# A change to a kernel

A Trainium2 kernel in raw Bass. Each change is traced through the code before it is run; then its result is given, and at the end why.

## The inputs

From the reference program:

~~~python
kernel_name = 'mk_conv_attn_hybrid_d2_conv_nchw256_r2_8558f2'
~~~

The reference program's inputs, by name, type and shape:

~~~text
x: float32 [8, 128, 32, 32]
L0_conv_dw_w: float32 [128, 1, 3, 3]
L0_conv_dw_b: float32 [128]
L0_conv_om_w: float32 [216, 128]
L0_conv_om_b: float32 [216]
L0_conv_vp_w: float32 [128, 128]
L0_conv_vp_b: float32 [128]
L0_conv_op_w: float32 [128, 128]
L1_attn_Wq: float32 [128, 256]
L1_attn_bq: float32 [256]
L1_attn_Wk: float32 [128, 256]
L1_attn_bk: float32 [256]
L1_attn_Wv: float32 [128, 128]
L1_attn_bv: float32 [128]
L1_attn_Wo: float32 [128, 128]
L1_attn_bo: float32 [128]
L1_attn_rel_bias: float32 [8, 65]
L1_attn_ln1_g: float32 [128]
L1_attn_ln1_b: float32 [128]
L1_attn_W_lin: float32 [128, 128]
L1_attn_b_lin: float32 [128]
L1_attn_ln2_g: float32 [128]
L1_attn_ln2_b: float32 [128]
L1_ffn_Wr: float32 [128, 8]
L1_ffn_br: float32 [8]
L1_ffn_ln_g: float32 [8, 128]
L1_ffn_ln_b: float32 [8, 128]
L1_ffn_W1: float32 [8, 128, 512]
L1_ffn_b1: float32 [8, 512]
L1_ffn_W2: float32 [8, 512, 128]
L1_ffn_b2: float32 [8, 128]
~~~

## The kernel

This version passes the check below. Parts that the changes do not touch are left out, as marked.

~~~python
from contextlib import ExitStack
import concourse.bass as bass
from concourse import mybir
ALU = mybir.AluOpType
ACT = mybir.ActivationFunctionType
AX = mybir.AxisListType
F32 = mybir.dt.float32
I32 = mybir.dt.int32
BF16 = mybir.dt.bfloat16
U32 = mybir.dt.uint32
P = 128
IMAGES, SIDE = 8, 32
PIX = SIDE * SIDE
TOK = IMAGES * PIX
CH = 512
HALF = SIDE // 2
NCH = TOK // CH
TPC = CH // P
GROUPS, CG, K = 8, 16, 9
GK = GROUPS * K
WIN5 = 25
# ... lines 22 to 31 left out
BLOCKS = 2 * TOK // P + EXPERTS
# ... lines 33 to 38 left out
def sb(nc, st, name, shape, dt=F32):
    return st.enter_context(nc.sbuf_tensor(name, shape, dt))
def ps(nc, st, name, shape=(P, CH), dt=F32):
    return st.enter_context(nc.psum_tensor(name, list(shape), dt))
def sem(nc, st, name):
    return st.enter_context(nc.semaphore(name))
def front(nc, d, X, VP, OM, flag):
    with ExitStack() as st:
# ... lines 47 to 49 left out
        omT = sb(nc, st, "f_omT", [P, 3 * GK])
        omb = sb(nc, st, "f_omb", [P, 3 * GK])
# ... lines 52 to 99 left out
        with nc.Block() as block:
# ... lines 101 to 139 left out
            def _(dve):
                dve.wait_ge(w_in, 16 * 8)
                for k in range(PT):
                    dve.tensor_scalar(diag[k][:], ident[:], dww[:, k:k + 1], None, ALU.mult).then_inc(shaped, 1)
                dve.tensor_copy(dwbb[:], dwb[:].to_broadcast([P, P])).then_inc(shaped, 1)
# ... lines 145 to 155 left out
                dve.tensor_tensor(dev[:], mv[:, :, 0], p_stat[:, 0:8], ALU.subtract).then_inc(stat, 1)
                dve.tensor_copy(gmean[:], p_stat[:, 0:8]).then_inc(folded, 1)
                dve.wait_ge(stat, 2)
                dve.tensor_tensor(var[:], dev[:], dev[:], ALU.mult).then_inc(folded, 1)
# ... lines 160 to 164 left out
                dve.scalar_tensor_tensor(nb[:], gmean[:], -1.0, rs[:], ALU.mult, ALU.mult).then_inc(stat, 1)
                dve.wait_ge(biased, 1)
                dve.tensor_tensor(omb[:], omb[:], p_val[1][:, 0:3 * GK], ALU.add).then_inc(folded, 1)
                def taps(n, j):
# ... lines 169 to 171 left out
                    for k in range(PT, K):
                        for h in range(2):
# ... lines 174 to 179 left out
                                dve.wait_ge(tap_done, n * TD + 2 * (k - PT - 1) + h + 1)
                                before = out
                            dve.scalar_tensor_tensor(out, src, dww[:, k:k + 1], before, ALU.mult, ALU.add)\
                               .then_inc(tap_done, 1)
                def offsets(n, j):
                    for q in range(4):
                        dve.wait_ge(om_done, n * 4 + q + 1)
                        dve.tensor_tensor(
                            OM[:, bass.ds(n * 8 + 2 * q, 2), :],
                            p_om[q][:, 0:6 * GK].rearrange("p (t c) -> p t c", t=2),
                            omb[:].rearrange("p (t c) -> p t c", t=1).to_broadcast([P, 2, 3 * GK]),
                            ALU.add).then_inc(om_out, 1)
                    dve.wait_ge(om_out, n * 4 + 4)
                    dve.tensor_reduce(fmax[:, bass.ds(n, 1)], OM[:, bass.ds(n * 8, 8), 0:2 * GK],
                                      AX.XY, ALU.max, apply_absolute_value=True).then_inc(folded, 1)
                def image(n, j):
                    taps(n, j)
                    if not isinstance(n, int) or n:
                        offsets(n - 1, 1 - j)
                images(dve, image)
                offsets(IMAGES - 1, 1)
                dve.wait_ge(folded, 2 * IMAGES + 3)
                dve.tensor_reduce(fone[:], fmax[:], AX.X, ALU.max).then_inc(stat, 1)
                dve.wait_ge(avg, 3)
                dve.tensor_reduce(ftop[:], p_stat[0:1, 0:P], AX.X, ALU.max).then_inc(stat, 1)
                dve.wait_ge(stat, 7)
                dve.tensor_scalar(flag[:], ftop[:], 1.0, None, ALU.is_gt).then_inc(stat, 1)
            @block.tensor
            def _(pe):
                pe.wait_ge(w_in, 16 * 8)
                pe.wait_ge(shaped, PT + 1)
                pe.matmul(p_val[1][:, 0:3 * GK], dwbb[:], omT[:], start=True, stop=True).then_inc(biased, 1)
                pe.wait_ge(stat, 1)
                pe.matmul(p_stat[:, 0:8], g4[:], mv[:, :, 0], start=True, stop=True).then_inc(avg, 1)
                pe.wait_ge(stat, 3)
                pe.matmul(p_stat[:, 8:16], g4[:], var[:], start=True, stop=True).then_inc(avg, 1)
                pe.wait_ge(folded, IMAGES + 3)
                pe.wait_ge(rooted, 1)
                def offsets(n, j):
                    if not isinstance(n, int) or n:
                        pe.wait_ge(om_out, n * 4)
                    for q in range(4):
                        pe.wait_ge(tap_done, n * TD + (TD - 1 + q // 2))
                        for t in range(2):
                            last = pe.matmul(p_om[q][:, t * 3 * GK:(t + 1) * 3 * GK],
                                             omin[j][:, (2 * q + t) * P:(2 * q + t + 1) * P], omT[:],
                                             start=True, stop=True)
                        last.then_inc(om_done, 1)
                def image(n, j):
                    pe.wait_ge(normed, n + 1)
                    if not isinstance(n, int) or n:
                        pe.wait_ge(val_out, n * 2)
                    for h in range(2):
                        pe.matmul(p_val[h][:], vpT[:],
                                  xnp[j][:, 1 + h * HALF:1 + (h + 1) * HALF, 1:1 + SIDE],
                                  start=True, stop=True).then_inc(val_done, 1)
                    for h in range(2):
                        if not isinstance(n, int) or n:
                            pe.wait_ge(tap_done, n * TD - TD + h + 1)
                        for k in range(PT):
                            last = pe.matmul(p_dw[h][:], diag[k][:],
                                             xnp[j][:, k // 3 + h * HALF:k // 3 + (h + 1) * HALF,
                                                    k % 3:k % 3 + SIDE],
                                             start=(k == 0), stop=(k == PT - 1))
                        last.then_inc(dw_done, 1)
                    if not isinstance(n, int) or n:
                        offsets(n - 1, 1 - j)
                images(pe, image)
                offsets(IMAGES - 1, 1)
                pe.wait_ge(stat, 6)
                pe.transpose(p_stat[0:1, 0:P], fone[:], ident[:]).then_inc(avg, 1)
def sample_fast(nc, d, X, VP, OM):
    ROWS = 3 * GROUPS * 5
    pool_taps = (1, 5, 8, 12, 15, 19, 22)
    dve_taps = [t for t in range(WIN5) if t not in pool_taps]
    TAPS = dict(a=dve_taps[1::2], b=dve_taps[0::2], c=pool_taps)
    kind = {t: k for k in TAPS for t in TAPS[k]}
    NA, NBT, NC = (len(TAPS[k]) for k in "abc")
    ND = NA + NBT
    LAGS = dict(a=4, c=7)
# ... lines 260 to 265 stand in the diff
        opT = sb(nc, st, "s_opT", [P, P])
        zero = sb(nc, st, "s_zero", [P, 1])
# ... lines 268 to 274 stand in the diff
        prod_b = [sb(nc, st, f"s_pb{i}", [P, CH]) for i in range(3)]
        prod_c = [sb(nc, st, f"s_pc{i}", [P, CH]) for i in range(2)]
        wide = [sb(nc, st, f"s_wide{i}", [P, CH]) for i in range(2)]
        acc = [sb(nc, st, f"s_acc{j}", [P, CH]) for j in range(2)]
        NB = 4
# ... lines 280 to 286 stand in the diff
            return p_bc[bank_of["turn", r]][:].bitcast(BF16).rearrange("p (q w) -> p q w", q=2)
        w_in = sem(nc, st, "s_w_in")
        zeroed = sem(nc, st, "s_zeroed")
        cast = sem(nc, st, "s_cast")
# ... lines 291 to 296 stand in the diff
        mid = sem(nc, st, "s_mid")
        low = sem(nc, st, "s_low")
        turned = sem(nc, st, "s_turned")
        stored = sem(nc, st, "s_stored")
        bc = sem(nc, st, "s_bc")
        mul = sem(nc, st, "s_mul")
        widened = sem(nc, st, "s_widened")
        mul_c = sem(nc, st, "s_mul_c")
        summed = sem(nc, st, "s_summed")
        sum_a = sem(nc, st, "s_sum_a")
# ... lines 307 to 313 stand in the diff
            chunk(0, 0, 0)
            chunk(1, 1, 0)
            with eng.Fori(1, IMAGES - 1) as n:
                chunk(n * 2, 0, n)
                chunk(n * 2 + 1, 1, n)
            chunk(NCH - 2, 0, IMAGES - 1)
            chunk(NCH - 1, 1, IMAGES - 1)
        def window(n, h, t):
            y, x = t // 5, t % 5
            return VP[:, bass.ds(n, 1), h * HALF + y:h * HALF + y + HALF, x:x + SIDE] \
                .rearrange("p o a b -> p (o a) b")
        with nc.Block() as block:
            @block.sync
            def _(sp):
                sp.dma_start(prod_a[0][:, 0:P], d["c_ident"]).then_inc(w_in, 16)
                sp.dma_start(opT[:], d["op_wT"]).then_inc(w_in, 16)
                sp.dma_start(PR[0:ROWS].rearrange("p a b t k -> p (a b t k)")[:, 0:5 * P],
                             d["c_select"].rearrange("r b c -> r (b c)")).then_inc(w_in, 16)
            @block.gpsimd
            def _(pool):
                nc.gpsimd.memset(zero[:], 0.0).then_inc(zeroed, 1)
                def chunk(c, j, n):
                    for t in range(WIN5):
                        if kind[t] == "b" and t != TAPS["b"][0]:
                            b = TAPS["b"].index(t)
                            pool.wait_ge(mul, c * ND + dve_taps.index(t) + 1)
                            if b == 1:
                                if not known(c) or c >= 2:
                                    pool.wait_ge(outp, c - 1)
                                before = prod_b[0][:]
                            else:
                                pool.wait_ge(summed, c * (NBT - 1) + b - 1)
                                before = acc[j][:]
                            nc.gpsimd.tensor_tensor(acc[j][:], before, prod_b[b % 3][:], ALU.add)\
                              .then_inc(summed, 1)
                        if kind[t] == "c":
                            i = TAPS["c"].index(t)
                            k = (j * NC + i) % 2
                            pool.wait_ge(widened, c * NC + i + 1)
                            if not known(c) or c * NC + i >= 2:
                                pool.wait_ge(sum_c, c * NC + i - 1)
                            nc.gpsimd.tensor_tensor(
                                prod_c[k][:].rearrange("p (a b) -> p a b", a=HALF),
                                wide[k][:].rearrange("p (a b) -> p a b", a=HALF),
                                window(n, j, t), ALU.mult).then_inc(mul_c, 1)
                chunks(pool, chunk)
            @block.scalar
            def _(act):
                act.wait_ge(w_in, 48)
                act.wait_ge(zeroed, 1)
                act.activation(ident[:], prod_a[0][:, 0:P], ACT.Copy)\
                   .then_inc(cast, 1)
                act.activation(sel[:].rearrange("p b c -> p (b c)"),
                               PR[0:ROWS].rearrange("p a b t k -> p (a b t k)")[:, 0:5 * P], ACT.Copy)\
                   .then_inc(cast, 1)
                def factors(c):
                    off = OM[:, bass.ds(c * TPC, TPC), 0:2 * GK].rearrange("p t (a k) -> p a t k", a=2)
                    if not known(c) or c:
                        act.wait_ge(step, c * STEPS)
                    act.activation(fac[:, :, 1], off, ACT.Abs).then_inc(sized, 1)
                    act.activation(fac[:, :, 0], off, ACT.Relu, scale=-1.0)
# ... lines 375 to 395 stand in the diff
                        act.wait_ge(bc, (c - 1) * WIN5)
                    act.wait_ge(turned, c * 3 + r + 1)
                    q, w = 2 * r, min(2, 5 - 2 * r)
                    act.activation(AT[j][:, q:q + w], turns(r)[0:ROWS, 0:w], ACT.Copy).then_inc(stored, 1)
                def chunk(c, j, n):
                    for t in range(WIN5):
                        ahead = not known(c) or c + 1 < NCH
                        if ahead and t == 0:
                            take_high(c + 1)
                        if t == 2 and (not known(c) or c + 2 < NCH):
                            factors(c + 2)
                        if ahead and t == 5:
                            take_mid(c + 1)
                        if ahead and t in STORES:
                            store_rows(c + 1, 1 - j, STORES.index(t))
                        if kind[t] == "c":
                            i = TAPS["c"].index(t)
                            act.wait_ge(bc, c * WIN5 + t + 1)
                            if not known(c) or c * NC + i >= 2:
# ... lines 415 to 431 stand in the diff
                    if k == 0:
                        dve.wait_ge(sized, c * 2 + 2)
# ... lines 434 to 470 stand in the diff
                    if kind[t] == "a":
                        a = TAPS["a"].index(t)
                        out = prod_a[a % 3]
                        if not known(c) or c * NA + a >= 3:
                            dve.wait_ge(sum_a, c * NA + a - 2)
                    else:
                        b = TAPS["b"].index(t)
                        out = prod_b[b % 3]
                        if b >= 3:
                            dve.wait_ge(summed, c * (NBT - 1) + max(b - 3, 1))
                        elif not known(c) or c:
                            dve.wait_ge(summed, c * (NBT - 1) + b - 2)
                    dve.tensor_tensor(out[:].rearrange("p (a b) -> p a b", a=HALF),
                                      p_bc[bank_of["spread", t]][:].rearrange("p (a b) -> p a b", a=HALF),
                                      window(n, h, t), ALU.mult).then_inc(mul, 1)
                def residual(c, j):
                    dve.wait_ge(outp, c + 1)
                    cols = X[:, bass.ds(c * CH, CH)]
                    dve.tensor_tensor(cols, cols, p_out[j][:], ALU.add).then_inc(resid, 1)
                def chunk(c, j, n):
                    for t in range(WIN5):
                        if kind[t] != "c":
                            multiply(c, n, j, t)
                        if not known(c) or c + 1 < NCH:
                            if t == 1:
                                split_rest(c + 1)
                            if t == 5:
                                split_low(c + 1)
                        if (not known(c) or c + 2 < NCH) and 5 <= t < 5 + WEIGHT_STEPS:
                            weights(c + 2, t - 5)
                        if t == TAKE and (not known(c) or c):
                            residual(c - 1, 1 - j)
                dve.wait_ge(cast, 2)
                for k in range(WEIGHT_STEPS):
                    weights(0, k)
                split_rest(0)
                split_low(0)
                for k in range(WEIGHT_STEPS):
                    weights(1, k)
                chunks(dve, chunk)
                residual(NCH - 1, 1)
            @block.tensor
            def _(pe):
                pe.wait_ge(cast, 2)
                def free(c, place):
                    at, chunk = place - NB, c
                    if at < 0:
                        at, chunk = at + len(ORDER), c - 1
                        if known(c) and chunk < 0:
                            return
                    kind_, b = ORDER[at]
                    if kind_ == "turn":
                        if known(c) and chunk + 1 >= NCH:
                            free(chunk, at)
                        else:
                            pe.wait_ge(stored, (chunk + 1) * 3 + b + 1)
                    elif kind[b] == "c":
                        pe.wait_ge(widened, chunk * NC + TAPS["c"].index(b) + 1)
                    else:
                        pe.wait_ge(mul, chunk * ND + dve_taps.index(b) + 1)
                def turn(c, r):
                    if r == 0:
                        pe.wait_ge(low, c + 1)
                    if not known(c) or c:
                        free(c - 1, ORDER.index(("turn", r)))
                    for q in range(2 * r, min(2 * r + 2, 5)):
                        for t in range(TPC):
                            last = pe.transpose(turns(r)[0:ROWS, q % 2, t * P:(t + 1) * P],
                                                parts[:, t, q].rearrange("p a b -> p (a b)"), ident[:])
                    last.then_inc(turned, 1)
                def spread(c, j, t):
                    if t % 10 == 0:
                        pe.wait_ge(stored, 3 if known(c) and c == 0 else c * 3 + t // 10 + 1)
                    free(c, ORDER.index(("spread", t)))
                    pe.matmul(p_bc[bank_of["spread", t]][:], sel[:, t % 5, :], AT[j][:, t // 5, :],
                              start=True, stop=True).then_inc(bc, 1)
                def sum_up(c, j, t):
                    if kind[t] == "a":
                        a = TAPS["a"].index(t)
                        pe.wait_ge(mul, c * ND + dve_taps.index(t) + 1)
                        if a == 0 and (not known(c) or c >= 2):
# ... lines 552 to 554 left out
                    else:
                        i = TAPS["c"].index(t)
# ... lines 557 to 562 left out
                def sums_due(c, j, t):
                    for k in "ac":
                        b = t - LAGS[k]
                        if b < 0 and kind[b + WIN5] == k and (not known(c) or c):
                            sum_up(c - 1, 1 - j, b + WIN5)
                        if 0 <= b < WIN5 and kind[b] == k:
                            sum_up(c, j, b)
                def chunk(c, j, n):
                    for t in range(WIN5):
                        spread(c, j, t)
                        sums_due(c, j, t)
                        if t in ROUNDS and (not known(c) or c + 1 < NCH):
                            turn(c + 1, ROUNDS.index(t))
                        if t == CLOSE and (not known(c) or c):
# ... lines 577 to 580 left out
                for t in range(max(LAGS.values())):
                    for k in "ac":
                        b = t + WIN5 - LAGS[k]
                        if b < WIN5 and kind[b] == k:
                            sum_up(NCH - 1, 1, b)
                close(NCH - 1, 1)
def sample_general(nc, d, X, VP, OM, flag):
    TPI = PIX // P
    with ExitStack() as st:
# ... lines 590 to 593 left out
        kern = sb(nc, st, "g_kern", [P, 2, GK])
        pos = sb(nc, st, "g_pos", [P, 2, GK])
        W = [sb(nc, st, f"g_W{a}", [P, GK, SIDE]) for a in range(2)]
# ... lines 597 to 601 left out
        S = sb(nc, st, "g_S", [P, P])
# ... lines 603 to 611 left out
        step = sem(nc, st, "g_step")
# ... lines 613 to 624 left out
        with nc.Block() as block:
# ... lines 626 to 636 left out
            def _(dve):
                far = dve.value_load(flag[0:1, 0:1])
                with dve.If(far > 0):
                    dve.wait_ge(w_in, 16 * (IMAGES + 5))
                    with dve.Fori(0, IMAGES) as n:
# ... lines 642 to 645 left out
                        with dve.Fori(0, TPI) as t:
                            c = n * TPI + t
                            for a in range(2):
                                dve.scalar_tensor_tensor(
                                    pos[:, a], OM[:, bass.ds(c, 1), a * GK:(a + 1) * GK]
                                    .rearrange("p o k -> p (o k)"), pix[:, bass.ds(t, 1), a]
                                    , kern[:, a], ALU.add, ALU.add).then_inc(step, 1)
                            dve.wait_ge(step, c * 2 + 2)
                            for a in range(2):
                                dve.tensor_tensor(
                                    W[a][:], pos[:, a].rearrange("p (k o) -> p k o", o=1)
                                    .to_broadcast([P, GK, SIDE]),
                                    line[:].rearrange("p (o s) -> p o s", o=1).to_broadcast([P, GK, SIDE]),
                                    ALU.subtract).then_inc(dist, 1)
                            dve.wait_ge(tent, c * 2 + 2)
                            dve.tensor_tensor(
                                W[0][:], W[0][:], OM[:, bass.ds(c, 1), 2 * GK:3 * GK]
                                .rearrange("p o k -> p k o").to_broadcast([P, GK, SIDE]),
                                ALU.mult).then_inc(part, 1)
                            with dve.Fori(0, GROUPS) as g:
                                cg = c * GROUPS + g
                                dve.wait_ge(turned, cg * 2)
                                for k in range(K):
                                    wy = W[0][:, bass.ds(g * K + k, 1), :].rearrange("p o s -> p s o")\
                                        .to_broadcast([P, SIDE, SIDE])
                                    wx = W[1][:, bass.ds(g * K + k, 1), :].to_broadcast([P, SIDE, SIDE])
                                    dve.wait_ge(part, (c + 1) + cg * 17 + max(2 * k - 1, 0))
                                    out = AG[:].rearrange("p (a b) -> p a b", a=SIDE) if k == 0 else outer[:]
                                    dve.tensor_tensor(out, wy, wx, ALU.mult).then_inc(part, 1)
# ... lines 675 to 680 left out
                            dve.wait_ge(applied, c * GROUPS + GROUPS)
# ... lines 682 to 689 left out
            def _(act):
                far = act.value_load(flag[0:1, 0:1])
                with act.If(far > 0):
                    with act.Fori(0, IMAGES) as n:
                        for h in range(2):
                            act.wait_ge(vturn, n + 1)
                            act.activation(VT[:, h * 4:h * 4 + 4].rearrange("p m c -> p (m c)"), p_tr[h][:],
                                           ACT.Copy).then_inc(vout, 1)
                        with act.Fori(0, TPI) as t:
                            c = n * TPI + t
                            for a in range(2):
                                act.wait_ge(dist, c * 2 + a + 1)
                                act.activation(W[a][:], W[a][:], ACT.Abs).then_inc(moved, 1)
                                act.wait_ge(moved, c * (2 + 2 * GROUPS) + a + 1)
                                act.activation(W[a][:], W[a][:], ACT.Relu, bias=1.0, scale=-1.0)\
                                   .then_inc(tent, 1)
                            with act.Fori(0, GROUPS) as g:
                                cg = c * GROUPS + g
                                act.wait_ge(applied, cg)
                                for h in range(2):
                                    act.wait_ge(turned, cg * 2 + h + 1)
                                    act.activation(AGT[:, h * 4:h * 4 + 4].rearrange("p m c -> p (m c)"),
                                                   p_tr[h][:], ACT.Copy).then_inc(moved, 1)
                act.nop()
            @block.tensor
            def _(pe):
                far = pe.value_load(flag[0:1, 0:1])
                with pe.If(far > 0):
                    pe.wait_ge(w_in, 16 * (IMAGES + 5))
                    with pe.Fori(0, IMAGES) as n:
                        pe.wait_ge(image, n + 1)
                        pe.wait_ge(moved, n * (TPI * (2 + 2 * GROUPS)))
# ... lines 722 to 725 left out
                        with pe.Fori(0, TPI) as t:
                            c = n * TPI + t
                            with pe.Fori(0, GROUPS) as g:
                                cg = c * GROUPS + g
# ... lines 730 to 737 left out
                                pe.wait_ge(moved, c * (2 + 2 * GROUPS) + 2 + 2 * g + 2)
# ... lines 739 to 757 left out
def within(c):
    return not isinstance(c, int) or 0 <= c < NCH
# ... lines 760 to 767 left out
def token_norm(nc, d, X, XA, const):
    LAGS = 1
    with ExitStack() as st:
# ... lines 771 to 781 left out
        with nc.Block() as block:
# ... lines 783 to 792 left out
            def _(pe):
                pe.wait_ge(w_in, 48)
                def step(s, k, h):
# ... lines 796 to 804 left out
                skewed(pe, NCH, LAGS, step, 4, 4)
            @block.scalar
            def _(act):
                act.preload_act_table_set("natural_log_exp_and_others")
                act.wait_ge(cleared, 3)
                def step(s, k, h):
# ... lines 811 to 821 left out
                skewed(act, NCH, LAGS, step, 4, 4)
            @block.vector
            def _(dve):
                with dve.Fori(0, NCH // 4) as i:
                    for k in range(4):
# ... lines 827 to 829 left out
                        dve.tensor_tensor(XA[:, bass.ds(i * 2 + k // 2, 1), off:off + CH]
                                          .rearrange("p o w -> p (o w)"), p_c[k][:], sq[k][:],
                                          ALU.mult).then_inc(written, 1)
def attention(nc, d, XA, const):
# ... lines 834 to 842 left out
    with ExitStack() as st:
# ... lines 844 to 891 left out
        def plan(s):
            known = isinstance(s, int)
            ahead, keys, out = not known or s + 1 < NS, not known or s + 2 < NS, not known or s > 0
# ... lines 895 to 904 left out
        def numbered(s, unit=None):
# ... lines 906 to 910 left out
            elif isinstance(s, int) and s == 0:
# ... lines 912 to 939 left out
        with nc.Block() as block:
# ... lines 941 to 974 left out
            def _(pe):
                pe.wait_ge(w_in, 16 * NW)
                pe.wait_ge(cleared, 6)
                def product(item, number, bank, need, img=None):
# ... lines 979 to 988 left out
                    elif kind == "v":
# ... lines 990 to 1000 left out
                def scores(t, place, u, lead):
                    j, kj, hf = place % 2, (place // 2) % 2, place % 2
# ... lines 1003 to 1026 left out
                def mix(t, place, u):
                    j = place % 2
# ... lines 1029 to 1049 left out
                def body(s, place, n=None):
                    loop = n is not None
                    known = isinstance(s, int)
                    if loop:
                        img = dict(q=(n + (place % 2), (place + 1) % 2), k=(n + 1, place % 2))
                    for u in range(US):
                        t = s * US + u
                        if not known or t + 1 < NU:
                            nxt = (u + 1) // US
                            lead = None
                            if nxt:
                                _, dn, an = start(s)
                                lead = (an + 2, dn + (2 if not known or s + 2 < NS else 0))
                            scores(t + 1, (place + nxt) % 4, (u + 1) % US, lead)
                        if not known or t >= 2:
                            turn_out(t - 2, u)
                        due = numbered(s, u)
                        def make(x):
                            if loop:
                                product(*x, img=dict(img, ring=(place + 1) % 2))
# ... lines 1070 to 1076 left out
                        if not known or t >= 1:
                            if u == 1:
                                pe.wait_ge(dve_took, start(s)[1])
                            mix(t - 1, place if u else (place - 1) % 4, (u - 1) % US)
# ... lines 1081 to 1089 left out
            def _(act):
# ... lines 1091 to 1102 left out
                def copy_pt(t, u):
# ... lines 1104 to 1106 left out
                    act.activation(PT[u % 2][:, NT // 2:, :], p_t[0:QW, 1], ACT.Copy).then_inc(pt_act, 1)
                def copy_out(t, place, u):
                    act.wait_ge(oturned, t + 1)
                    act.activation(OT[place % 2][:, u * P:(u + 1) * P],
                                   p_o[:, HEADS * VW:HEADS * VW + P], ACT.Copy).then_inc(ostored, 1)
# ... lines 1112 to 1115 left out
                def body(s, place, n=None):
                    known = isinstance(s, int)
                    for u in range(US):
                        t = s * US + u
                        if not known or t >= 2:
                            copy_out(t - 2, place if u >= 2 else (place - 1) % 4, (u - 2) % US)
                        for x in numbered(s, u):
                            if x[0][1] == "q":
                                take(*x, (place + 1) % 2)
                        if not known or t + 1 < NU:
# ... lines 1126 to 1131 left out
            def _(dve):
# ... lines 1133 to 1137 left out
                def take(item, number, bank, need, ring, kj, kh, n, h):
# ... lines 1139 to 1144 left out
                    elif kind == "v":
                        dve.tensor_tensor(V[ring][:, m * UB:(m + 1) * UB, :, 0:DV],
                                          p_m[bank][0:QW].rearrange("p (b h w) -> p b h w", b=UB, h=HEADS),
                                          bv[0:QW].rearrange("p (o h w) -> p o h w", o=1, h=HEADS)
                                          .to_broadcast([QW, UB, HEADS, DV]), ALU.add).then_inc(dve_took, 1)
# ... lines 1150 to 1154 left out
                def soft(t, place, u):
                    which = 0 if (place % 2, u) == (0, 0) else 2 if (place % 2, u) == (1, US - 1) else 1
# ... lines 1157 to 1159 left out
                    dve.scalar_tensor_tensor(
                        E[u % 2][:].rearrange("p (r h) w -> p r (h w)", h=2),
                        p_s[:, :, 0:2 * QW], float(DK) ** -0.5,
                        bias[which][:].rearrange("p r h w -> p r (h w)"), ALU.mult, ALU.add)\
# ... lines 1164 to 1172 left out
                def scale(t, u):
# ... lines 1174 to 1179 left out
                    dve.tensor_tensor(O[u % 2][:].rearrange("p (h w) -> p h w", h=HEADS), po[:, :, 0:DV],
                                      rsum[:, u % 2, :].rearrange("p (h o) -> p h o", o=1)
                                      .to_broadcast([P, HEADS, DV]), ALU.mult).then_inc(scaled, 1)
# ... lines 1183 to 1189 left out
                def body(s, place, n=None):
                    known = isinstance(s, int)
                    n_ = s // 2 if known else n
                    for u in range(US):
                        t = s * US + u
                        if not known or t + 1 < NU:
                            soft(t + 1, (place + (u + 1) // US) % 4, (u + 1) % US)
                        for x in numbered(s, u):
                            if x[0][1] != "q":
                                take(*x, (place + 1) % 2, (place // 2 + 1) % 2, place % 2,
                                     n_ if place % 2 else n_ - 1, (place + 1) % 2)
                        copy_pt(t, u)
                        if not known or t >= 1:
                            scale(t - 1, u - 1)
                        if u == US - 1 and (not known or s + 2 < NS):
                            stage(s + 2, place % 2, n_ + 1, place % 2)
# ... lines 1206 to 1209 left out
def feed_forward(nc, d, X, XA, const):
    LAGS = 4
    with ExitStack() as st:
# ... lines 1213 to 1236 left out
        with nc.Block() as block:
# ... lines 1238 to 1242 left out
            def _(pe):
# ... lines 1244 to 1246 left out
                def step(s, k, h):
# ... lines 1248 to 1280 left out
                skewed(pe, NCH, LAGS, step, 2, LAGS + 2)
            @block.scalar
            def _(act):
# ... lines 1284 to 1295 left out
                def step(s, k, h):
# ... lines 1297 to 1312 left out
                skewed(act, NCH, LAGS, step, 2, LAGS + 2)
            @block.vector
            def _(dve):
# ... lines 1316 to 1318 left out
                def step(s, k, h):
                    c = s - 4
                    if within(c):
                        dve.wait_ge(inverted[1], c * 2 + 2)
                        dve.scalar_tensor_tensor(z[k][:], p_c2[k][:], g2, sq2[k][:], ALU.mult, ALU.mult)\
# ... lines 1324 to 1333 left out
                    if within(c):
# ... lines 1335 to 1337 left out
                        dve.scalar_tensor_tensor(xs[1 - k][:], p_c1[1 - k][:], g1, sq1[1 - k][:],
                                                 ALU.mult, ALU.mult).then_inc(scaled[0], 1)
                skewed(dve, NCH, LAGS, step, 2, LAGS + 2)
def dispatch(nc, d, X, const, ew, table, slots):
    NT = 2 * TPC
    GRP = IMAGES
    NR = 23
    with ExitStack() as st:
# ... lines 1346 to 1363 left out
        LT = sb(nc, st, "m_LT", [P, NT, EXPERTS])
# ... lines 1365 to 1415 left out
        with nc.Block() as block:
# ... lines 1417 to 1461 left out
            def _(pe):
                def front(g):
# ... lines 1464 to 1466 left out
                    for q in range(2):
                        for t in range(TPC):
                            last = pe.transpose(p_t[h][q][:, t * P:(t + 1) * P], tile(g, q * TPC + t), ident[:])
# ... lines 1470 to 1499 left out
            def _(act):
                act.preload_act_table_set("natural_log_exp_and_others")
                act.wait_ge(cleared, 6)
                for g in range(GRP):
# ... lines 1504 to 1511 left out
                    for c in range(2):
# ... lines 1513 to 1515 left out
                        for t in range(NT):
                            ins = act.activation(pay[c][h][:, t, 0:P],
                                                 p_t[h][t // TPC][:, t % TPC * P:(t % TPC + 1) * P], ACT.Identity,
                                                 bias=nb[h][:, t:t + 1], scale=inv[h][:, 1, t:t + 1])
                        ins.then_inc(paid, 1)
            @block.vector
            def _(dve):
# ... lines 1523 to 1525 left out
                def note(g):
                    h, n = g % 2, g * 3
                    for q in range(2):
                        dve.wait_ge(turned, g * 2 + q + 1)
                        for t in range(TPC):
                            ins = dve.bn_stats(stats[h][:, q * TPC + t, 0, :], p_t[h][q][:, t * P:(t + 1) * P])
                    ins.then_inc(noted, 1)
                    dve.wait_ge(noted, n + 1)
                    for t in range(NT):
                        ins = dve.bn_aggr(mv[h][:, t, :], stats[h][:, t, :, :])
                    ins.then_inc(noted, 1)
                    dve.wait_ge(noted, n + 2)
                    dve.tensor_scalar(spread[h][:, 0], mv[h][:, :, 1], EPS, None, ALU.add)
                    dve.tensor_scalar(spread[h][:, 1], mv[h][:, :, 1], 1.0 + EPS, EPS * EPS, ALU.mult, ALU.add)\
                       .then_inc(noted, 1)
                def choose(g):
                    h, r = g % 2, g * NR
                    dve.wait_ge(rooted, g + 1)
                    dve.scalar_tensor_tensor(nb[h][:], mv[h][:, :, 0], -1.0, inv[h][:, 1], ALU.mult, ALU.mult)\
                       .then_inc(shifted, 1)
                    dve.wait_ge(judged, g + 1)
                    dve.tensor_tensor(LT[:], p_r[h][:, 0:COUNTS].rearrange("p (t e) -> p t e", t=NT),
                                      inv[h][:, 0].rearrange("p (t o) -> p t o", o=1)
                                      .to_broadcast([P, NT, EXPERTS]), ALU.mult).then_inc(route, 1)
                    dve.wait_ge(route, r + 1)
                    dve.tensor_tensor(LT[:], LT[:], br[:].rearrange("p (o e) -> p o e", o=1)
                                      .to_broadcast([P, NT, EXPERTS]), ALU.add).then_inc(route, 1)
                    dve.wait_ge(route, r + 2)
                    for t in range(NT):
                        ins = dve.max(top[:, t, :], LT[:, t, :])
                    ins.then_inc(route, 1)
                    dve.wait_ge(route, r + 3)
                    dve.tensor_tensor(dif[:], top[:, :, 1], top[:, :, 0], ALU.subtract).then_inc(tops, 1)
                    for t in range(NT):
                        ins = dve.max_index(idx[:, t, :], top[:, t, :], LT[:, t, :])
                    ins.then_inc(route, 1)
# ... lines 1562 to 1564 left out
                    numb = num[:].rearrange("p (o e) -> p o e", o=1).to_broadcast([P, NT, EXPERTS])
                    for c in range(2):
                        dve.tensor_tensor(hot[:, c], numb, fidx[:, :, c:c + 1].to_broadcast([P, NT, EXPERTS]),
# ... lines 1568 to 1570 left out
                def place_rows(g):
# ... lines 1572 to 1588 left out
                    dve.tensor_tensor(at[:], src[:], cnt[:, 1], ALU.subtract).then_inc(route, 1)
                    dve.tensor_tensor(base_row[:], total[:], region[:], ALU.add).then_inc(route, 1)
                    dve.wait_ge(route, r + 16)
                    dve.tensor_tensor(at[:], at[:], base_row[:].rearrange("p (o e) -> p o e", o=1)
                                      .to_broadcast([P, NT, EXPERTS]), ALU.add).then_inc(route, 1)
# ... lines 1594 to 1596 left out
                    for c in range(2):
                        dve.wait_ge(route, r + 19 + 2 * c)
                        dve.tensor_tensor(wpos[:], at[:], hot[:, c], ALU.mult).then_inc(route, 1)
# ... lines 1600 to 1607 left out
                    dve.tensor_tensor(pay[1][h][:, :, P + 1:P + 2], sm[:].rearrange("p (t o) -> p t o", o=1),
                                      ex[:].rearrange("p (t o) -> p t o", o=1), ALU.mult).then_inc(labelled, 1)
# ... lines 1610 to 1626 left out
                dve.tensor_scalar(rtab[:], blk[:], float(P), None, ALU.mult).then_inc(route, 1)
                dve.wait_ge(route, base + 6)
                dve.tensor_scalar(nblk[:, 2, :], nblk[:, 0, :], -float(P), float(REGION), ALU.mult, ALU.add)
# ... lines 1630 to 1635 left out
                for e in range(EXPERTS):
# ... lines 1637 to 1640 left out
                    dve.scalar_tensor_tensor(rtab[:], past[:], nblk[:, 2, e:e + 1], rtab[:], ALU.mult, ALU.add)\
# ... lines 1642 to 1648 left out
                for e in range(EXPERTS):
                    dve.tensor_scalar(ew.w1[:, e, :], ew.w1[:, e, :], ew.lng[:, e:e + 1], None, ALU.mult)\
# ... lines 1651 to 1662 left out
def experts(nc, const, ew, table, slots, picks):
    with ExitStack() as st:
# ... lines 1665 to 1686 left out
        with nc.Block() as block:
# ... lines 1688 to 1716 left out
            def _(pe):
# ... lines 1718 to 1737 left out
                def step(s, j, i, lo=0, hi=BLOCKS):
# ... lines 1739 to 1743 left out
                for s in range(NBX):
                    step(s, s, 0)
                with pe.Fori(1, BLOCKS // NBX) as i:
                    for j in range(NBX):
                        step(i * NBX + j, j, i)
                for s in range(BLOCKS, BLOCKS + 2):
                    step(s, s % NBX, 0, hi=0)
            @block.scalar
            def _(act):
                def scale_out(b, j):
                    act.wait_ge(biased, b + 1)
                    act.activation(yw[j][:], yb[j][:], ACT.Copy, scale=rows[j][:, P + 1:P + 2])\
                       .then_inc(weighted, 1)
                def gelus(b, j):
                    e = act.value_load(table[0:1, 1, bass.ds(b, 1)], min_val=0, max_val=EXPERTS - 1)
                    act.wait_ge(up, b + 1)
                    for q in range(HC):
                        ins = act.activation(hT[j % 2][:, q, :], p_h[j % 2][:, q * P:(q + 1) * P], ACT.Gelu,
                                             bias=b1[:, bass.ds(e, 1), q:q + 1].rearrange("p o h -> p (o h)"))
                    ins.then_inc(gelu, 1)
                def step(s, j):
# ... lines 1765 to 1768 left out
                for s in range(NBX):
                    step(s, s)
                with act.Fori(1, BLOCKS // NBX) as i:
                    for j in range(NBX):
                        step(i * NBX + j, j)
                for s in range(BLOCKS, BLOCKS + 2):
                    step(s, s % NBX)
            @block.vector
            def _(dve):
# ... lines 1778 to 1791 left out
                def step(s, j):
# ... lines 1793 to 1795 left out
                for s in range(NBX):
                    step(s, s)
                with dve.Fori(1, BLOCKS // NBX) as i:
                    for j in range(NBX):
                        step(i * NBX + j, j)
                for s in range(BLOCKS, BLOCKS + 2):
                    step(s, s % NBX)
def combine(nc, const, ew, X, picks, out):
    NB = 3
    with ExitStack() as st:
        y = [[sb(nc, st, f"c_y{c}{j}", [P, TPC, P]) for j in range(NB)] for c in range(2)]
# ... lines 1807 to 1812 left out
        with nc.Block() as block:
            @block.sync
            def _(sp):
                for c in range(NCH):
# ... lines 1817 to 1823 left out
            def _(dve):
                for c in range(NCH + 1):
                    if c < NCH:
# ... lines 1827 to 1837 left out
            def _(pe):
                for c in range(NCH):
# ... lines 1840 to 1843 left out
                    for t in range(TPC):
# ... lines 1845 to 1847 left out
            def _(act):
                for c in range(NCH):
# ... lines 1850 to 1852 left out
                for j in range(NB):
                    act.wait_ge(stored[j], base + 16 * len(range(j, NCH, NB)))
def program(nc, d, out, dbg=None):
    with ExitStack() as st:
        X = sb(nc, st, "X", [P, TOK])
        with ExitStack() as st1:
            VP = sb(nc, st1, "VP", [P, IMAGES, PAD5, PAD5])
            OM = sb(nc, st1, "OM", [P, TOK // P, 3 * GK])
# ... lines 1861 to 1867 left out
        with ExitStack() as st1:
# ... lines 1869 to 1879 left out
            if dbg: dbg("mid", dict(X=X, table=table))
            experts(nc, const, ew, table, slots, picks)
            combine(nc, const, ew, X, picks, out)
def arrays_of(inp):
# ... lines 1884 to 1889 left out
    om = g("L0_conv_om_w").reshape(GROUPS, 3 * K, P)
    ob = g("L0_conv_om_b").reshape(GROUPS, 3 * K)
    parts = [slice(0, 2 * K, 2), slice(1, 2 * K, 2), slice(2 * K, 3 * K)]
    n["om_wT"] = np.ascontiguousarray(np.concatenate([om[:, s].reshape(GK, P) for s in parts]).T)
    n["om_b"] = np.concatenate([ob[:, s].reshape(GK) for s in parts])
# ... lines 1895 to 1899 left out
    sel = np.zeros((3, GROUPS, 5, 5, P), np.float32)
    for g_ in range(GROUPS):
        for b in range(5):
            sel[:, g_, b, b, g_ * CG:(g_ + 1) * CG] = 1
    n["c_select"] = sel.reshape(3 * GROUPS * 5, 5, P)
# ... lines 1905 to 1926 left out
    n["c_dest"] = (np.arange(TOK, dtype=np.int32).reshape(NCH // 2, 2 * TPC, P).transpose(2, 0, 1)[:, :, None]
# ... lines 1928 to 1935 left out
    point = np.tile(np.arange(K), GROUPS)
    kern = np.stack([point // 3 - 1, point % 3 - 1]).astype(np.float32)
    n["c_kernel"] = np.broadcast_to(kern, (P, 2, GK)).copy()
# ... lines 1939 to 1951 left out
~~~

## The check

Each version is built for the chip and then run in the instruction-level simulator with its race detector on. The run must end, and the outputs must be finite and agree with the reference within bounds. A version can fail by a data race, a semaphore race, a deadlock, NaN or inf, wrong values, a read of memory that it has not written, or a refusal by the build. The simulator fills memory that was never written with NaN and refuses most reads of bytes that still belong to an earlier tile.

## Change 1, to the kernel above

~~~diff
--- before.py
+++ after.py
@@ -260,6 +260,7 @@
     CLOSE, TAKE = 11, 14
     ROUNDS = (8, 12, 16)
     STORES = (10, 14, 18)
+    PLACES = (5, 6, 7, 8)
     with ExitStack() as st:
         ident = sb(nc, st, "s_ident", [P, P], BF16)
         sel = sb(nc, st, "s_sel", [ROWS, 5, P], BF16)
@@ -268,7 +269,7 @@
         MY = sb(nc, st, "s_MY", [P, 3, TPC, GK])
         PR = sb(nc, st, "s_PR", [P, 3, 3, TPC, GK])
         fac = sb(nc, st, "s_fac", [P, 2, 3, TPC, GK])
-        rest = sb(nc, st, "s_rest", [P, TPC, 5, GROUPS * 5])
+        rest = sb(nc, st, "s_rest", [P, 5, TPC, GROUPS * 5])
         parts = sb(nc, st, "s_parts", [P, TPC, 5, 3, GROUPS * 5], BF16)
         AT = [sb(nc, st, f"s_AT{j}", [ROWS, 5, CH], BF16) for j in range(2)]
         prod_a = [sb(nc, st, f"s_pa{i}", [P, CH]) for i in range(3)]
@@ -280,7 +281,10 @@
         ORDER = [x for u in range(WIN5) for x in [("spread", u)] + ([("turn", ROUNDS.index(u))] if u in ROUNDS else [])]
         bank_of = {x: i % NB for i, x in enumerate(ORDER)}
         p_A = ps(nc, st, "s_A", (P, 2 * CH))
-        A = p_A[:, 0:TPC * GROUPS * WIN5].rearrange("p (t g w) -> p t g w", t=TPC, g=GROUPS)
+        NA_ = TPC * GROUPS * WIN5
+        A = p_A[:, 0:NA_].rearrange("p (a u b) -> p a u b", a=5, b=5)
+        A_rows = p_A[:, 0:NA_].rearrange("p (a t w) -> p a t w", a=5, t=TPC)
+        cols_ = p_A[:, NA_:NA_ + 3 * GK].rearrange("p (q k) -> p q k", q=3)
         p_bc = [ps(nc, st, f"s_pbc{i}") for i in range(NB)]
         p_out = [ps(nc, st, f"s_pout{j}") for j in range(2)]
         def turns(r):
@@ -291,6 +295,7 @@
         cleared = sem(nc, st, "s_cleared")
         step = sem(nc, st, "s_step")
         sized = sem(nc, st, "s_sized")
+        placed = sem(nc, st, "s_placed")
         coef = sem(nc, st, "s_coef")
         high = sem(nc, st, "s_high")
         left = sem(nc, st, "s_left")
@@ -307,7 +312,7 @@
         sum_c = sem(nc, st, "s_sum_c")
         outp = sem(nc, st, "s_outp")
         resid = sem(nc, st, "s_resid")
-        STEPS = 2
+        STEPS = 1 + TPC
         def known(c):
             return isinstance(c, int)
         def chunks(eng, chunk):
@@ -375,21 +380,25 @@
                     act.activation(fac[:, :, 2], off, ACT.Relu)
                     act.wait_ge(sized, c * 2 + 1)
                     act.activation(fac[:, :, 1], fac[:, :, 1], ACT.Copy, scale=-1.0, bias=1.0).then_inc(sized, 1)
+                def place(c, t):
+                    if t:
+                        act.wait_ge(step, c * STEPS + t + 1)
+                    else:
+                        act.wait_ge(sized, c * 2 + 2)
+                    act.activation(cols_, fac[:, 1, :, t], ACT.Copy).then_inc(placed, 1)
                 def take_high(c):
                     act.wait_ge(coef, c * 9 + 9)
                     if not known(c) or c:
                         act.wait_ge(turned, c * 3)
-                    for t in range(TPC):
-                        act.activation(parts[:, t, :, 0].rearrange("p q (g b) -> p q g b", b=5),
-                                       A[:, t].rearrange("p g (q b) -> p q g b", b=5),
-                                       ACT.Copy).then_inc(high, 1)
+                    act.activation(parts[:, :, :, 0].rearrange("p t a w -> p a t w"), A_rows, ACT.Copy)\
+                       .then_inc(high, 1)
                 def clear():
-                    act.activation(p_A[:, 0:TPC * GROUPS * WIN5],
-                                   zero[:].to_broadcast([P, TPC * GROUPS * WIN5]), ACT.Copy)\
+                    act.activation(p_A[:, 0:NA_], zero[:].to_broadcast([P, NA_]), ACT.Copy)\
                        .then_inc(cleared, 1)
                 def take_mid(c):
-                    act.wait_ge(left, c * TPC + TPC)
-                    act.activation(parts[:, :, :, 1], rest[:], ACT.Copy).then_inc(mid, 1)
+                    act.wait_ge(left, c + 1)
+                    act.activation(parts[:, :, :, 1].rearrange("p t a w -> p a t w"), rest[:], ACT.Copy)\
+                       .then_inc(mid, 1)
                     clear()
                 def store_rows(c, j, r):
                     if r == 0 and (not known(c) or c >= 2):
@@ -415,17 +424,23 @@
                                 act.wait_ge(mul_c, c * NC + i - 1)
                             act.activation(wide[(j * NC + i) % 2][:], p_bc[bank_of["spread", t]][:], ACT.Copy)\
                                .then_inc(widened, 1)
+                        if t in PLACES and (not known(c) or c + 2 < NCH):
+                            place(c + 2, PLACES.index(t))
                 factors(0)
+                clear()
+                for b in range(TPC):
+                    place(0, b)
                 factors(1)
-                clear()
                 take_high(0)
                 take_mid(0)
+                place(1, 0)
                 for r in range(3):
                     store_rows(0, 0, r)
+                    place(1, r + 1)
                 chunks(act, chunk)
             @block.vector
             def _(dve):
-                WEIGHT_STEPS = 13
+                WEIGHT_STEPS = 1 + TPC + 9
                 def weights(c, k):
                     m = OM[:, bass.ds(c * TPC, TPC), 2 * GK:3 * GK]
                     b = c * STEPS
@@ -434,37 +449,35 @@
                         dve.tensor_tensor(MY[:], fac[:, 0],
                                           m.rearrange("p (o t) k -> p o t k", o=1).to_broadcast([P, 3, TPC, GK]),
                                           ALU.mult).then_inc(step, 1)
-                    elif k < 4:
+                    elif k < STEPS:
                         if k == 1:
                             dve.wait_ge(step, b + 1)
-                        q = k - 1
-                        ins = dve.tensor_tensor(
-                            PR[:, q].rearrange("p r t k -> p r (t k)"), MY[:].rearrange("p r t k -> p r (t k)"),
-                            fac[:, 1, q].rearrange("p (o t) k -> p o (t k)", o=1).to_broadcast([P, 3, TPC * GK]),
-                            ALU.mult)
-                        if q == 2:
-                            ins.then_inc(step, 1)
+                        s = k - 1
+                        dve.wait_ge(placed, c * TPC + s + 1)
+                        dve.tensor_tensor(
+                            PR[:, :, :, s],
+                            MY[:, :, s].rearrange("p (o r) k -> p o r k", o=1).to_broadcast([P, 3, 3, GK]),
+                            cols_.rearrange("p q (o k) -> p q o k", o=1).to_broadcast([P, 3, 3, GK]),
+                            ALU.mult).then_inc(step, 1)
                     else:
-                        i = k - 4
+                        i = k - STEPS
                         q, r = i // 3, i % 3
-                        v = A.rearrange("p t g (a b) -> p (t g) a b", a=5)[:, :, r:r + 3, q:q + 3]
-                        w = PR[:, q, r].rearrange("p t (g a b) -> p (t g) a b", a=3, b=3)
+                        v = A[:, r:r + 3, :, q:q + 3]
+                        w = PR[:, q, r].rearrange("p t k -> p (t k)").rearrange("p (u a b) -> p a u b", a=3, b=3)
                         if i:
                             dve.wait_ge(coef, c * 9 + i)
                         else:
-                            dve.wait_ge(step, b + 2)
+                            dve.wait_ge(step, b + STEPS)
                             dve.wait_ge(cleared, c + 1)
                         dve.tensor_tensor(v, v, w, ALU.add).then_inc(coef, 1)
                 def split_rest(c):
-                    dve.wait_ge(high, c * TPC + TPC)
-                    for t in range(TPC):
-                        dve.tensor_tensor(rest[:, t].rearrange("p q (g b) -> p q g b", b=5),
-                                          A[:, t].rearrange("p g (q b) -> p q g b", b=5),
-                                          parts[:, t, :, 0].rearrange("p q (g b) -> p q g b", b=5),
-                                          ALU.subtract).then_inc(left, 1)
+                    dve.wait_ge(high, c + 1)
+                    dve.tensor_tensor(rest[:], A_rows, parts[:, :, :, 0].rearrange("p t a w -> p a t w"),
+                                      ALU.subtract).then_inc(left, 1)
                 def split_low(c):
                     dve.wait_ge(mid, c + 1)
-                    dve.tensor_tensor(parts[:, :, :, 2], rest[:], parts[:, :, :, 1], ALU.subtract)\
+                    dve.tensor_tensor(parts[:, :, :, 2].rearrange("p t a w -> p a t w"), rest[:],
+                                      parts[:, :, :, 1].rearrange("p t a w -> p a t w"), ALU.subtract)\
                        .then_inc(low, 1)
                 def multiply(c, n, h, t):
                     dve.wait_ge(bc, c * WIN5 + t + 1)
~~~

### Trace

1. The hunks, in order.
 - `PLACES = (5, 6, 7, 8)`: the trips at which ScalarE runs the new copies.
 - `rest` changes from [P, TPC, 5, 40] to [P, 5, TPC, 40], the same size.
 - `A` becomes (a u b) over `p_A`; `A_rows` and `cols_` are new views of it.
 - New semaphore `placed`; `STEPS` goes from 2 to 1 + 4 = 5.
 - ScalarE: new `place`, single-instruction `take_high`, permuted `take_mid`, new prologue order.
 - VectorE: `WEIGHT_STEPS` goes from 13 to 14, products are made per token tile from `cols_`, `v`/`w` are reshaped, and `split_rest`/`split_low` are reshaped.

2. Bounds. NA_ = 4*8*25 = 800 and `cols_` is 800 to 800+216 = 1016, inside the 1024 columns of `p_A`. PSUM use stays 2 + 4 + 2 = 8 banks. `cols_` lies in the second bank of `p_A`, which also holds A columns 512 to 799. The bank is therefore shared between ScalarE writes and VectorE accesses.

3. Layout. `A` index = a*160 + u*5 + b with u = t*8+g. `A_rows` index = a*160 + t*40 + w with w = g*5+b. These are the same cell. The old code sent A[t, g, (q b)] to parts[t, q, 0, (g b)]. The new one sends A_rows[a, t, w] to `parts[:, :, :, 0]` permuted to a, t, w, the same destination. `rest` is read and written in the a, t, w order everywhere (`take_mid`, `split_rest`, `split_low`).

4. Products. `PR[:, :, :, s]` is [P, 3, 3, 72]. The first input is MY[r, s, k] repeated over q, the second `cols_`[q, k] repeated over r. So PR[q, r, s, k] = MY[r] * fac[1, q], the old product. `w` is PR[q, r] flattened to 288 = 32*3*3 and seen as a, u, b: [P, 3, 32, 3]. `v = A[:, r:r+3, :, q:q+3]` is [P, 3, 32, 3]. Row offset r and column offset q are unchanged. Last trip k = 13: i = 8, q = r = 2, slices 2:5, in range.

5. Legality. Every new operand has partition plus at most three free dims, as the old `v` had. The Trainium skill's PSUM page allows VectorE one tensor input from PSUM. The product takes only `cols_` from there, the accumulate takes only `v`, and `split_rest` only `A_rows`. Writes to PSUM are fp32. An instruction crossing from one bank into the next already occurs in the old 800-column clear.

6. Does `cols_` hold written data before its first read? `place(0, 0)` waits sized 2, which `factors(0)` itself reaches, writes all 216 columns and makes placed 1. VectorE with k = 1, s = 0 waits `placed >= 0*4+0+1`. The bytes are written under that name.

7. Can `place` overwrite columns still being read? `place(c, t)` for t >= 1 waits `step >= 5c+t+1`. Steps: k = 0 gives 5c+1, s = 0 gives 5c+2. So t = 1 waits for the s = 0 product, and t = 3 waits 5c+4, the s = 2 product. For t = 0 in the loop the order is `take_mid(c-1)` first, which waits left c, set by `split_rest(c-1)`. That stands behind high, coef and step of chunk c-1, so the s = 3 read has ended. ✓.

8. Is there a same-bank collision between ScalarE and VectorE? The rule is bank by quadrant, not address.
 - ScalarE touches `p_A` in `take_high` (after coef 9c+9), `clear` and `place`.
 - After `split_rest(c-1)` VectorE's next `p_A` access is the s = 0 product of chunk c, which waits placed 4c+1. That increment follows `clear` on ScalarE's strict FIFO.
 - While `place(c, t)` runs for t = 1 to 3, VectorE has finished product t-1 and waits for placed 4c+t+1. A VectorE instruction in flight beside it would be a multiply from `p_bc`, which is not in `p_A`.
 - k = 5 waits step 5c+5, behind all four placed counts, and `cleared >= c+1`. `take_high(c)` then waits for all nine coef counts.
 The two engines alternate on these banks.

9. Could `fac` be overwritten early? `factors(c)` waits `step >= 5c`, so all products of c-1 are complete and with them its four `place` reads. MY: `weights(c, 0)` waits sized 2c+2, behind that same step count. PR: rewriting for c follows `high` of c-1, which follows its nine coef counts.

10. Prologue by hand. ScalarE: factors(0); clear (cleared 1); place(0,0); place(0,1..3) wait step 2, 3, 4; factors(1) waits step 5; take_high(0) waits coef 9; take_mid(0) waits left 1, then mid 1 and cleared 2; place(1,0) waits sized 4, giving placed 5. VectorE: weights(0, 0..13), split_rest(0), split_low(0), weights(1, ...); its s = 0 waits placed 5. `store_rows(0,0,0)` waits turned 1, which needs low 1 from `split_low(0)`, already past. place(1,1) waits step 7, which VectorE gives without TensorE. After r = 2, placed is 8. No cycle.

11. Middle trip, chunk c. Does ScalarE's new wait on VectorE close a cycle through TensorE? VectorE at t = 5 does split_low(c+1) (mid from ScalarE t = 5) and k = 0. At t = 6 it multiplies tap 6 and k = 1 needs ScalarE's `place` at t = 5. ScalarE t = 8 first widens tap 8, needing bc of tap 8. TensorE's spread(8) needs the bank of tap 4, a VectorE multiply already passed. Then place(c+2, 3) needs k = 3 at VectorE t = 8, which needs `place` at ScalarE t = 7. VectorE's tap 7 multiply needs spread 7, which needs mul of tap 3. TensorE's turn at t = 8 frees position 5, the widened tap 5, and that copy precedes `place` at t = 5. Each dependence points to an earlier trip, or to the same trip in one direction.

12. Last trips. `place` and `weights` share the guard c+2 < NCH. The loop ends at c = 13 and serves chunk 15; chunks 14 and 15 skip both. k reaches 13 at t = 18, before `take_high` of the next chunk.

13. Counts after the merge: `high` and `left` now rise once per chunk and are waited as c+1. No old TPC multiple remains in the printed waits on them. The printed TensorE code waits on `low`, unchanged. The lines left out of TensorE's `sum_up` and `close` are not printed and decide nothing here.

14. Weighing. The layouts agree, each count matches its waits, and no cycle appears. The riskiest new access is ScalarE's write of `cols_` in a bank VectorE also uses. It is closed by `act.wait_ge(step, c * STEPS + t + 1)` together with `dve.wait_ge(placed, c * TPC + s + 1)`, and for t = 0 by `take_mid`'s wait on `left`. The forecast is a pass.

Verdict before the run: it passes the check (chance of passing: 88 in 100).

### Result

The version passed the check. It also gave the right result on a Trainium2 chip.

## Why change 1 passed

A near version failed with a data race:

~~~text
RaceCondition: Single-core race (core 0)
READ(s_fac) without proper synchronization with prior op WRITE(s_fac) which is Activation instruction #32, but this READ is only synchronized with Activation instructions through #29.
Prior Instruction I-1231 : ACT Activation wait:S[s_sized]>=1 out=[dt.float32@s_fac_set+288:[[1728, 128], [864, 2], [1, 288]]] in=[dt.float32@s_fac_set+288:[[1728, 128], [864, 2], [1, 288]], 1, -1, 0] func=ActivationFunctionType.Copy  update:S[s_sized]++1
[cut]
~~~

From that version to this one:

~~~diff
--- before.py
+++ after.py
@@ -384,4 +384,6 @@
                     if t:
                         act.wait_ge(step, c * STEPS + t + 1)
+                    else:
+                        act.wait_ge(sized, c * 2 + 2)
                     act.activation(cols_, fac[:, 1, :, t], ACT.Copy).then_inc(placed, 1)
                 def take_high(c):
~~~

The weakest place is ScalarE reading back its own work. `factors(c)` ends with a Copy that rewrites `fac[:, :, 1]` and raises `sized` to 2c+2. The new `place(c, 0)` then reads `fac[:, 1, :, 0]` on the same engine. The line that orders them is `act.wait_ge(sized, c * 2 + 2)`. For t >= 1 the wait is `step >= 5c+t+1`, at least 5c+2. It covers `fac` indirectly, because VectorE's `weights(c, 0)` waits for `sized` 2c+2 before any `step` of that chunk.

The near version lacks only the `else` branch. Its message names the unordered write: Activation #32, out `s_fac_set+288` with [864, 2], [1, 288], waiting `sized >= 1`. That is the Copy of `factors(0)`. The reader is synchronized only through #29. Counting back over two Relus, #29 is the Abs that raised `sized` to 1. The message as cut does not name the reader; it is likely `place(0, 0)`, with only `clear()` between them.

The deciding rule, that issue order on one engine does not order a write before a read, comes from the message. The Trainium skill's Vector engine page reports stale reads of this kind on trn2, for a ScalarE accumulator output used as the next `scale` too. A plain ScalarE stream read like this one is not measured there, and the near version's chip run is not run.

The trace in hindsight. The forecast was right. The alternation on `p_A` in steps 7 and 8, the prologue in step 10 and the per-chunk counts in step 13 recount correctly, for example `place(1, 1)` waiting `step` 7. One risk was left unasked: step 6 names the `sized` 2 wait but tests only whether `cols_` is written before its read, and step 9 asks only whether `fac` is overwritten early. Neither asks whether `place` reads `fac` after ScalarE's own Copy has completed, which is what the near version breaks. The pass settles the bank-sharing and cycle doubts for the simulator, and the chip run gave the right result. Step 13 mentions the left-out `sum_up` and `close` lines, but nothing rests on them.

To carry over. When a change adds an instruction that reads a buffer its own engine wrote shortly before, find the semaphore wait or explicit drain that covers the last of those writes, and check each branch of the new helper separately, the first trip above all.
